# A change to a kernel

A Trainium2 kernel in raw Bass. Each change is traced through the code before it is run; then its result is given, and at the end why.

## The inputs

From the reference program:

~~~python
kernel_name = 'mk_recurrent_d1_jaxref_r2_c3c93b'
_drawn_inputs = setup_inputs
def setup_inputs(seed: int=0):
    np.random.seed(seed)
    _w = jnp.asarray
    def _L0_attn_setup():
        import jax, jax.numpy as jnp
        import numpy as np
        B, S, D, O = (8, 1024, 512, 512)
        key = jax.random.key(seed)
        k_in, k_a, k_bc = jax.random.split(key, 3)
        inputs = jax.random.normal(k_in, (B, S, D), dtype=jnp.float32)
        A = jax.random.uniform(k_a, (D,), minval=-0.99, maxval=0.99, dtype=jnp.float32)
        BC = jax.random.normal(k_bc, (D, O), dtype=jnp.float32) / D
        return {'inputs': inputs, 'A': A, 'BC': BC}
    _L0_attn_in = _L0_attn_setup()
    def _L0_ffn_setup():
        import jax, jax.numpy as jnp
        import numpy as np
        B, S, H, E = (2, 4096, 512, 8)
        SCALE = 0.5
        key = jax.random.key(seed)
        k1, k2 = jax.random.split(key)
        x = jax.random.normal(k1, (B, S, H), dtype=jnp.float32)
        gate_w = jax.random.normal(k2, (E, H), dtype=jnp.float32) * 0.02
        coeff = SCALE * (1.0 + 0.05 * jnp.arange(E, dtype=jnp.float32))
        expert_w = coeff[:, None, None] * jnp.eye(H, dtype=jnp.float32)
        return {'x': x, 'gate_w': gate_w, 'expert_w': expert_w}
    _L0_ffn_in = _L0_ffn_setup()
    _d = {'L0_attn_inputs': _L0_attn_in['inputs'], 'L0_attn_A': _L0_attn_in['A'], 'L0_attn_BC': _L0_attn_in['BC'], 'L0_ffn_gate_w': _L0_ffn_in['gate_w'], 'L0_ffn_expert_w': _L0_ffn_in['expert_w']}
    _x0 = _d['L0_attn_inputs']
    _d['L0_attn_inputs'] = jax.random.normal(jax.random.fold_in(jax.random.key(seed), 1), (4, 2048, 512), dtype=_x0.dtype)
    del _x0
    return _d
def setup_inputs(seed=0):
    import zlib
    import numpy as np
    out = dict(_drawn_inputs(seed))
    spreads = {}
    factors = {}
    for name, (base, spread) in spreads.items():
        noise = np.random.default_rng([zlib.crc32(name.encode()), seed]).standard_normal(out[name].shape)
        drawn = base * np.exp(spread * noise) if base else spread * noise
        out[name] = jnp.asarray(drawn.astype(out[name].dtype))
    for name, factor in factors.items():
        out[name] = (out[name] * factor).astype(out[name].dtype)
    return out
~~~

## The kernel

This version passes the check below. Parts that the changes do not touch are left out, as marked.

~~~python
from contextlib import ExitStack
import numpy as np
import concourse.bass as bass
from concourse import mybir
ALU = mybir.AluOpType
ACT = mybir.ActivationFunctionType
AX = mybir.AxisListType
F32 = mybir.dt.float32
F32R = mybir.dt.float32r
BF16 = mybir.dt.bfloat16
I32 = mybir.dt.int32
P = 128
EPS = 1e-5
def bass_recurrent_routed(nc, x_in, a_in, bc_in, gate_in, expert_in, out):
    BATCH, SEQ, D = x_in.shape
    E = gate_in.shape[0]
    O = bc_in.shape[1]
    TOKENS = BATCH * SEQ
    CH = D // P
    TPG = 2
    GT = TPG * P
    GROUPS = TOKENS // GT
    GPB = SEQ // GT
    BLOCKS = E * CH
    TILES = TOKENS // P + E - 1
    XR = 4
    WR = 2
    RR = 6
    OR = 3
    LOOPS = TILES // RR - 1
    PAD = 16
    ROW = D + O + PAD
    LINE = 16
    TROWS = E * TOKENS // P + 8
    FILL = 640
    PLANNED = -(-TILES // 16) * 16
    LATE = 2
    LAST = (GROUPS - 1) % 2
    EMPTY = TOKENS
    assert D == O and BLOCKS == GROUPS and CH == 4 and WR == 2 and GPB % 4 == 0 and GROUPS % 4 == 0
    rows = nc.dram_tensor("token_rows", (TOKENS, ROW), F32).ap()
    table = nc.dram_tensor("slot_table", (TROWS, P * LINE), I32).ap()
    table_flat = table.rearrange("r (q w) -> (r q) w", w=LINE)
    table_fill = table.rearrange("r q -> (r q)").rearrange("(p n f) -> p n f", p=P, f=FILL)
    x_flat = x_in.rearrange("b s d -> (b s) d")
    x_g = x_flat.rearrange("(g t p) d -> g p t d", p=P, t=TPG)
    rows_g = rows.rearrange("(g t p) d -> g p t d", p=P, t=TPG)
    out_flat = out.rearrange("b s d -> (b s) d")
    w_e = expert_in.rearrange("e (f p) c -> e f p c", p=P)
    with ExitStack() as ctx:
        def sb(name, shape, dt):
            return ctx.enter_context(nc.sbuf_tensor(name, shape, dt))
        def sem(name):
            return ctx.enter_context(nc.semaphore(name))
        w_hi = sb("w_hi", [P, BLOCKS, D], F32R)
        w_lo = sb("w_lo", [P, BLOCKS, D], F32R)
        bc_hi = sb("bc_hi", [P, CH, O], F32R)
        bc_lo = sb("bc_lo", [P, CH, O], F32R)
        gate_col = sb("gate_col", [P, CH, E], F32)
        a_col = sb("a_col", [P, CH], F32)
        split = sb("split", [P, 2, 2, CH * GT], F32R)
        xnt = sb("xnt", [P, CH, GT], F32)
        SIZES = {"x": XR * TPG * D, "hs": 2 * CH * GT, "s": 2 * TPG * (O + PAD), "w": WR * D}
        work = sb("work", [P, sum(SIZES.values())], F32)
        at = dict(zip(SIZES, np.cumsum([0, *SIZES.values()]).tolist()))
        def part(start, *shape):
            flat = work[:, start:start + int(np.prod(shape))]
            names = "abcd"[:len(shape)]
            if len(shape) == 1:
                return flat
            return flat.rearrange(f"p ({' '.join(names)}) -> p {' '.join(names)}", **dict(zip(names, shape)))
        x_sb = part(at["x"], XR, TPG, D)
        hs = part(at["hs"], 2, CH, GT)
        s_out = part(at["s"], 2, TPG, O + PAD)
        w_stage = part(at["w"], WR, D)
        hs_hi = [split[:, v, 0, :].rearrange("p (c n) -> p c n", c=CH) for v in range(2)]
        hs_lo = [split[:, v, 1, :].rearrange("p (c n) -> p c n", c=CH) for v in range(2)]
        gate_raw = work[0:E, at["hs"] + CH * GT:at["hs"] + CH * GT + D]
        bc_raw = part(at["s"], CH, O)
        empty_ids = part(at["x"] + (XR - 1) * TPG * D, FILL).bitcast(I32)
        row_sb = part(0, RR, ROW)
        xn2 = part(RR * ROW, 2, D)
        o_sb = part(RR * ROW + 2 * D, OR, O)
        plan_at = RR * ROW + 2 * D + OR * O
        slot_tok = part(plan_at, TILES).bitcast(I32)
        assert plan_at >= at["w"] and plan_at + TILES <= sum(SIZES.values())
        blk_f = part(0, P)
        blk_i = part(2 * TPG * D, P * LINE).bitcast(I32).rearrange("p (q w) -> p q w", w=LINE)
        past = part(2 * P, TILES, E)[0:1]
        e_row_f = part(2 * P + TILES * E, TILES)[0:1]
        j_row = part(2 * P + TILES * (E + 1), TILES)[0:1]
        SUMS = 2 * P + TILES * (E + 2)
        tile_i = part(SUMS, 2, E).bitcast(I32)
        tile_f = part(SUMS + 2 * E, E)
        tile_cum = part(SUMS + 3 * E, E)
        done = part(SUMS + 4 * E, E)
        done_n = part(SUMS + 5 * E, E)
        assert SUMS + 6 * E <= 2 * TPG * D
        x2_hi = [split[:, v, 0, 0:D] for v in range(2)]
        x2_lo = [split[:, v, 1, 0:D] for v in range(2)]
        ident = sb("ident", [P, P], F32)
        before = sb("before", [P, P], BF16)
# ... lines 103 to 129 left out
        def bank(name, n=1):
            return ctx.enter_context(nc.psum_tensor(name, [P, n, 512], F32))
        ps_xt = bank("ps_xt", 2)
        ps_s = bank("ps_s", 4)
        ps_gate = bank("ps_gate")
        ps_w = bank("ps_w")
# ... lines 136 to 143 left out
        x2_ps = [ps_xt[:, v, :] for v in range(2)]
        z_ps = [ps_s[:, v, :] for v in range(2)]
        g_ps = [ps_s[:, 2 + v, :] for v in range(2)]
        x_loaded = [sem(f"x_loaded{v}") for v in range(XR)]
        x_first = sem("x_first")
# ... lines 149 to 180 left out
        scan_done = sem("scan_done")
        hi_done = sem("hi_done")
        lo_done = sem("lo_done")
        s_done = sem("s_done")
        s_taken = sem("s_taken")
        mv_taken = sem("mv_taken")
        mv_free = sem("mv_free")
# ... lines 188 to 216 left out
        def rounds(U, it, c, ring):
            return (U // ring) * it + c // ring
        def wait(engine, semaphore, count):
            if not (isinstance(count, int) and count <= 0):
                engine.wait_ge(semaphore, count)
        def block_of(whole, e, c):
            f = c % CH
            return whole[:, bass.ds(CH * (e + c // CH), CH), f * P:(f + 1) * P]
        @block.sync
        def _(sp):
            def load_x(it, c):
                nc.sync.dma_start(x_sb[:, c % XR], x_g[4 * it + c]).then_inc(x_loaded[c % XR], 16)
            def next_x(it, c):
                sp.wait_ge(xt_done, 4 * it + c + 1)
                load_x(it, c + XR)
            def copy_x(it, c):
                nc.sync.dma_start(rows_g[4 * it + c][:, :, 0:D], x_g[4 * it + c]).then_inc(x_copied, 16)
            def store_x(it, c):
                sp.wait_ge(x_loaded[c % XR], 16 * (rounds(4, it, c, XR) + 1))
                nc.sync.dma_start(rows_g[4 * it + c][:, :, 0:D], x_sb[:, c % XR]).then_inc(x_stored[c % XR], 16)
            def store_s(it, c):
                sp.wait_ge(s_taken, TPG * (4 * it + c + 1))
                sp.wait_ge(mv_taken, 4 * it + c + 1)
                nc.sync.dma_start(rows_g[4 * it + c][:, :, D:D + O + PAD], s_out[:, c % 2]).then_inc(s_stored[c % 2], 16)
            def load_w(it, c):
                wait(sp, wt_done, 4 * it + c - WR + 1)
                nc.sync.dma_start(w_stage[:, c % WR], w_e[it + c // CH, c % CH]).then_inc(w_loaded[c % WR], 16)
            nc.sync.dma_start(x_sb[:, 0, 0], x_g[0][:, 0]).then_inc(x_first, 16)
            nc.sync.dma_start(x_sb[:, 0, 1:], x_g[0][:, 1:]).then_inc(x_loaded[0], 16)
            nc.sync.dma_start(gate_raw, gate_in).then_inc(gate_loaded, 16)
            with nc.allow_non_contiguous_dma(reason="512 decay factors, once"):
                nc.sync.dma_start(a_col[:, :], a_in.rearrange("(c p) -> p c", p=P)).then_inc(a_loaded, 16)
            load_x(0, 1)
# ... lines 250 to 259 left out
            sp.wait_ge(pad_ready, 1)
            with sp.Fori(0, GROUPS // 4 - 1) as it:
                for c in range(4):
                    next_x(it, c)
# ... lines 264 to 274 left out
            for t in range(TPG):
                sp.wait_ge(s_taken, TPG * (GROUPS - 1) + t + 1)
                nc.sync.dma_start(rows_g[GROUPS - 1][:, t, D:D + O + PAD], s_out[:, LAST, t]).then_inc(s_stored[LAST], 16)
        @block.gpsimd
        def _(pool):
# ... lines 280 to 291 left out
            nc.gpsimd.iota(j_col[:, :], [[0, 1]], base=0, channel_multiplier=1,
                           allow_small_or_imprecise_dtypes=True).then_inc(const_ready, 1)
            nc.gpsimd.iota(token_id[:, :, :, :], [[GT, 2], [P, TPG], [0, LINE]], base=-2 * GT,
                           channel_multiplier=1).then_inc(const_ready, 1)
            pool.wait_ge(const_ready, 11)
            nc.gpsimd.affine_select(out=ident[:, :], in_=ident[:, :], compare_op=ALU.not_equal, fill=1.0,
                                    base=0, pattern=[[-1, P]], channel_multiplier=1).then_inc(const_ready, 1)
            nc.gpsimd.affine_select(out=before[:, :], in_=before[:, :], compare_op=ALU.is_gt, fill=0.0,
                                    base=0, pattern=[[1, P]], channel_multiplier=-1).then_inc(const_ready, 1)
            pool.wait_ge(const_ready, 13)
            def add_identity(it, c):
                w = w_stage[:, c % WR, (c % CH) * P:(c % CH + 1) * P]
                pool.wait_ge(w_loaded[c % WR], 16 * (rounds(4, it, c, WR) + 1))
                nc.gpsimd.tensor_tensor(w, w, ident[:, :], ALU.add).then_inc(w_ready, 1)
            def count(it, c):
                pool.wait_ge(onehot_ready, 4 * it + c + 1)
                wait(pool, rank_done, 4 * it + c)
                wait(pool, seen_ready, 4 * it + c)
                nc.gpsimd.tensor_tensor(seen[:, (c + 1) % 2], seen[:, c % 2], onehot[:, c % 2],
                                        ALU.add).then_inc(seen_ready, 1)
            def low_part(it, c):
                pool.wait_ge(hi_done, 4 * it + c + 1)
                wait(pool, s_done, TPG * (4 * it + c - 1))
                nc.gpsimd.tensor_tensor(hs_lo[c % 2], hs[:, c % 2], hs_hi[c % 2],
                                        ALU.subtract).then_inc(lo_done, 1)
            def ids_of(u):
                return token_id[:, u].rearrange("p t w -> p (t w)")
            def next_ids(it, c):
                v = c % 2
                wait(pool, id_stored[v], 32 * rounds(4, it, c, 2))
                nc.gpsimd.tensor_tensor(ids_of(v), ids_of(v), id_step[:, 0:1].to_broadcast([P, TPG * LINE]),
                                        ALU.add).then_inc(id_ready, 1)
            def scatter_ids(it, c):
                u = c % 4
                pool.wait_ge(table_empty, 16)
                pool.wait_ge(id_ready, 4 * it + c + 1)
                pool.wait_ge(slot_ready, 4 * it + c + 1)
                for t in range(TPG):
                    nc.gpsimd.indirect_dma_start(
                        out=table_flat, out_offset=bass.IndirectOffsetOnAxis(ap=slot_id[:, u, t:t + 1], axis=0),
                        in_=token_id[:, c % 2, t], in_offset=None,
                        bounds_check=E * TOKENS - 1, oob_is_err=False).then_inc(id_stored[c % 2], 16)
            pool.wait_ge(bc_loaded, 16)
            nc.gpsimd.tensor_copy(bc_hi[:, CH - 1], bc_raw[:, CH - 1]).then_inc(bc_last_hi, 1)
            pool.wait_ge(bc_last_hi, 1)
            nc.gpsimd.tensor_tensor(bc_lo[:, CH - 1], bc_raw[:, CH - 1], bc_hi[:, CH - 1],
                                    ALU.subtract).then_inc(bc_lo_done, 1)
            add_identity(0, 0)
            pool.wait_ge(bc_lo_done, 2)
            nc.gpsimd.memset(s_out[:, :, :, O + 2:], 0.0).then_inc(pad_ready, 1)
            low_part(0, 0)
            next_ids(0, 0)
            add_identity(0, 1)
            def group(it, c, left=2):
                count(it, c)
                if left >= 1:
                    low_part(it, c + 1)
                    next_ids(it, c + 1)
                scatter_ids(it, c)
                if left >= 2:
                    add_identity(it, c + 2)
            for c in range(4):
                group(0, c)
            with pool.Fori(1, GROUPS // 4 - 1) as it:
                for c in range(4):
                    group(it, c)
            for c in range(GROUPS - 4, GROUPS):
                group(0, c, left=GROUPS - 1 - c)
            nc.gpsimd.iota(j_row, [[1, TILES]], base=0, channel_multiplier=0,
                           allow_small_or_imprecise_dtypes=True).then_inc(j_row_ready, 1)
            for v in range(2):
                pool.wait_ge(id_stored[v], 32 * (GROUPS // 2))
            pool.wait_ge(blk_row_ready, 1)
            nc.gpsimd.indirect_dma_start(
                out=blk_i[0:PLANNED].rearrange("p q w -> p (q w)"), out_offset=None, in_=table,
                in_offset=bass.IndirectOffsetOnAxis(ap=blk_row[0:PLANNED, 0:1], axis=0),
                bounds_check=TROWS - 1, oob_is_err=False).then_inc(blk_loaded, 16)
            def gather(it, c):
                u = c % RR
                n = RR * it + c
                if not isinstance(it, int):
                    pool.to_reg(n - RR + 1)
                pool.wait_ge(x_copied, 16 * (XR - 1))
                for v in range(XR):
                    pool.wait_ge(x_stored[v], 16 * (GROUPS // XR - (1 if v < XR - 1 else 0)))
                if isinstance(it, int) and n < RR:
                    pool.wait_ge(slot_tok_ready, 1)
                    tok = slot_tok[:, n:n + 1]
                else:
                    pool.wait_ge(tok_in_ready, n - RR + 1)
                    pool.wait_ge(o_ready, n - RR + 1)
                    tok = tok_in[:, u]
                nc.gpsimd.indirect_dma_start(
                    out=row_sb[:, u], out_offset=None, in_=rows,
                    in_offset=bass.IndirectOffsetOnAxis(ap=tok, axis=0),
                    bounds_check=TOKENS - 1, oob_is_err=False).then_inc(row_loaded[u], 16)
            def scatter(it, c):
                u = c % OR
                n = RR * it + c
                if not isinstance(it, int):
                    pool.to_reg(n + 1)
                pool.wait_ge(slot_tok_ready, 1)
                pool.wait_ge(tok_out_ready, n + 1)
                pool.wait_ge(o_ready, n + 1)
                nc.gpsimd.indirect_dma_start(
                    out=out_flat, out_offset=bass.IndirectOffsetOnAxis(ap=tok_out[:, u], axis=0),
                    in_=o_sb[:, u], in_offset=None,
                    bounds_check=TOKENS - 1, oob_is_err=False).then_inc(out_stored[u], 16)
            for v in range(2):
                pool.wait_ge(s_stored[v], 16 * (GROUPS // 2 + (TPG - 1 if v == LAST else 0)))
            for c in range(RR):
                gather(0, c)
            with pool.Fori(0, LOOPS) as it:
                for c in range(RR):
                    scatter(it, c)
                    gather(it, c + RR)
            for c in range(RR * LOOPS, TILES):
                scatter(0, c)
                if c + RR < TILES:
                    gather(0, c + RR)
            for u in range(OR):
                pool.wait_ge(out_stored[u], 16 * len(range(u, TILES, OR)))
        @block.scalar
        def _(act):
            def root(it, c):
                act.wait_ge(var_ready, 4 * it + c + 1)
                wait(act, shift_ready, 4 * it + c)
                nc.scalar.activation(std2[:, :], mv[:, c % 4, :, 1], ACT.Sqrt, bias=eps_col[:, 0:1],
                                     scale=4.0).then_inc(std_ready, 1)
            def normalise(it, c, t):
                if t == 0:
                    wait(act, x_stored[c % XR], 16 * (rounds(4, it, c, XR) - (1 if c % XR < XR - 1 else 0) + 1))
                    act.wait_ge(shift_ready, 4 * it + c + 1)
                xt = x_sb[:, c % XR, t]
                nc.scalar.activation(xt, xt, ACT.Identity, bias=shift[:, c % 2, t:t + 1],
                                     scale=mv[:, c % 4, t, 1:2]).then_inc(xn_ready, 1)
            def copy_tail(it, c):
                act.wait_ge(xt_done, 4 * it + c + 1)
                wait(act, score_done, 4 * it + c)
                nc.scalar.copy(xnt[:, CH // 2:], xt_ps[:, CH // 2:]).then_inc(xnt_tail, 1)
            def copy_head(it, c):
                act.wait_ge(scan_done, CH * (4 * it + c) + CH // 2)
                nc.scalar.copy(xnt[:, :CH // 2], xt_ps[:, :CH // 2]).then_inc(xnt_head, 1)
            def high_part(it, c):
                act.wait_ge(scan_done, CH * (4 * it + c + 1))
                wait(act, s_done, TPG * (4 * it + c - 1))
                nc.scalar.copy(hs_hi[c % 2], hs[:, c % 2]).then_inc(hi_done, 1)
            def block_high(it, c):
                act.wait_ge(wt_done, 4 * it + c + 1)
                nc.scalar.copy(block_of(w_hi, it, c), w_turned).then_inc(w_hi_done, 1)
            def take_s(it, c):
                v = c % 2
                wait(act, s_stored[v], 16 * rounds(4, it, c, 2))
                nc.scalar.copy(s_out[:, v, :, O:O + 2], mv[:, c % 4]).then_inc(mv_taken, 1)
                for t in range(TPG):
                    act.wait_ge(s_done, TPG * (4 * it + c) + t + 1)
                    nc.scalar.copy(s_out[:, v, t, 0:O], ps_s[:, 2 * v + t, :]).then_inc(s_taken, 1)
            act.wait_ge(const_ready, 13)
            nc.scalar.activation(warm[:, :], eps_col[:, 0:1], ACT.Sqrt).then_inc(root_loaded, 1)
            root(0, 0)
            act.wait_ge(gate_turned, 1)
            nc.scalar.copy(gate_col[:, :, :], gate_ps).then_inc(gate_ready, 1)
            normalise(0, 0, 0)
            normalise(0, 0, 1)
            root(0, 1)
            copy_tail(0, 0)
            copy_head(0, 0)
            act.wait_ge(bc_loaded, 16)
            nc.scalar.copy(bc_hi[:, :CH - 1], bc_raw[:, :CH - 1]).then_inc(bc_hi_done, 1)
            high_part(0, 0)
            normalise(0, 1, 0)
            normalise(0, 1, 1)
            def group(it, c, left=3, start=False):
                if left >= LATE:
                    block_high(it, c)
                if left >= 1:
                    copy_tail(it, c + 1)
                    copy_head(it, c + 1)
                if not start:
                    take_s(it, c - 1)
                if left >= 1:
                    high_part(it, c + 1)
                if start:
                    root(0, 2)
                if left >= 2:
                    normalise(it, c + 2, 0)
                if left >= 2:
                    normalise(it, c + 2, 1)
                if left >= 3:
                    root(it, c + 3)
            for c in range(4):
                group(0, c, start=(c == 0))
            with act.Fori(1, GROUPS // 4 - 1) as it:
                for c in range(4):
                    group(it, c)
            for c in range(GROUPS - 4, GROUPS):
                group(0, c, left=GROUPS - 1 - c)
            take_s(0, GROUPS - 1)
            for c in range(GROUPS - LATE, GROUPS):
                block_high(0, c)
            act.wait_ge(root_loaded, 1)
            nc.scalar.activation(warm[:, :], eps_col[:, 0:1], ACT.Silu).then_inc(silu_loaded, 1)
            def high_x2(it, c):
                act.wait_ge(x2_done, RR * it + c + 1)
                wait(act, z_done, RR * it + c - 1)
                nc.scalar.copy(x2_hi[c % 2], x2_ps[c % 2]).then_inc(x2_hi_done, 1)
            def silu(it, c):
                act.wait_ge(z_done, RR * it + c + 1)
                wait(act, prod_done, RR * it + c - 1)
                nc.scalar.activation(g_ps[c % 2], z_ps[c % 2], ACT.Silu).then_inc(silu_done, 1)
            def ids_in(it, c):
                wait(act, row_loaded[c % RR], 16 * rounds(RR, it, c, RR))
                nc.scalar.copy(tok_in[:, c % RR], slot_tok[:, bass.ds(RR * it + c, 1)]).then_inc(tok_in_ready, 1)
            def ids_out(it, c):
                wait(act, out_stored[c % OR], 16 * rounds(RR, it, c, OR))
                nc.scalar.copy(tok_out[:, c % OR], slot_tok[:, bass.ds(RR * it + c, 1)]).then_inc(tok_out_ready, 1)
            def tile(it, c, ahead=True):
                silu(it, c)
                high_x2(it, c + 2)
                ids_out(it, c)
                if ahead:
                    ids_in(it, c + RR)
            act.wait_ge(slot_tok_ready, 1)
            high_x2(0, 0)
            high_x2(0, 1)
            for c in range(RR):
                tile(0, c)
            with act.Fori(1, LOOPS) as it:
                for c in range(RR):
                    tile(it, c)
            for c in range(RR * LOOPS, TILES - 2):
                tile(0, c, ahead=c + RR < TILES)
            for c in range(TILES - 2, TILES):
                silu(0, c)
                ids_out(0, c)
        @block.vector
        def _(dve):
            U = GPB
            def statistics(it, c, start=False):
                if start:
                    dve.wait_ge(x_first, 16)
                else:
                    dve.wait_ge(x_loaded[c % XR], 16 * (rounds(U, it, c, XR) + 1))
                for t in range(TPG):
                    if start and t == 1:
                        dve.wait_ge(x_loaded[0], 16)
                    last = nc.vector.bn_stats(stats[:, t, :], x_sb[:, c % XR, t])
                last.then_inc(stats_done, 1)
            def variance(it, c):
                for t in range(TPG):
                    last = nc.vector.bn_aggr(mv[:, c % 4, t], stats[:, t, :])
                last.then_inc(var_ready, 1)
            def scan(it, c):
                n = U * it + c
                v = c % 2
                dve.wait_ge(xt_done, n + 1)
                wait(dve, lo_done, n - 1)
                wait(dve, scan_done, CH * n)
                for k in range(CH):
                    if k == CH // 2:
                        dve.wait_ge(xnt_tail, n + 1)
                    start = 0.0 if c % GPB == 0 else hs[:, 1 - v, k, GT - 1:GT]
                    nc.vector.tensor_tensor_scan(hs[:, v, k, :], a_col[:, k:k + 1].to_broadcast([P, GT]),
                                                 xt_ps[:, k, :], start, ALU.mult, ALU.add).then_inc(scan_done, 1)
            def deviation(it, c, step):
# ... lines 557 to 569 left out
                elif step == 3:
                    dve.wait_ge(dev_step, 4 * n + 3)
                    nc.vector.reciprocal(m[:, :, 1], std[:, :]).then_inc(dev_step, 1)
                else:
                    dve.wait_ge(dev_step, 4 * n + 4)
                    wait(dve, xn_ready, TPG * (n - 1))
                    nc.vector.scalar_tensor_tensor(shift[:, c % 2], m[:, :, 0], -1.0, m[:, :, 1], ALU.mult,
                                                   ALU.mult).then_inc(shift_ready, 1)
            def place(it, c, step):
                n = U * it + c
                u = c % 4
                if step == 0:
                    dve.wait_ge(rank_done, n + 1)
                    nc.vector.tensor_tensor(placed[:, :, :], rank_ps, onehot[:, c % 2], ALU.mult).then_inc(gate_step, 1)
                else:
                    dve.wait_ge(gate_step, 4 * n + 4)
                    wait(dve, id_stored[c % 2], 32 * (rounds(U, it, c, 2) - 1))
                    with nc.allow_low_precision(reason="one whole number below 2**24 and zeros: the sum is exact"):
                        nc.vector.tensor_reduce(slot_id[:, u], placed[:, :, :], AX.X, ALU.add).then_inc(slot_ready, 1)
            def route(it, c, ahead, behind=True):
# ... lines 590 to 621 left out
            def block_low(it, c):
                n = U * it + c
                dve.wait_ge(w_hi_done, n + 1)
                nc.vector.tensor_tensor(block_of(w_lo, U // CH * it, c), w_turned, block_of(w_hi, U // CH * it, c),
                                        ALU.subtract).then_inc(w_lo_done, 1)
# ... lines 627 to 635 left out
            dve.wait_ge(bc_hi_done, 1)
            nc.vector.tensor_tensor(bc_lo[:, :CH - 1], bc_raw[:, :CH - 1], bc_hi[:, :CH - 1],
                                    ALU.subtract).then_inc(bc_lo_done, 1)
            route(0, 0, False, behind=False)
            def group(it, c, left=3, start=False):
                if left >= 1:
                    scan(it, c + 1)
                if start:
                    statistics(0, 2)
                    dve.wait_ge(stats_done, 3)
                    variance(0, 2)
                if left == 0:
                    place(it, c, 0)
                    place(it, c, 1)
                if left >= LATE:
                    block_low(it, c)
                if start:
                    for step in range(5):
                        deviation(0, 2, step)
                if left >= 3:
                    statistics(it, c + 3)
                    dve.wait_ge(stats_done, U * it + c + 4)
                    wait(dve, mv_taken, U * it + c)
                    dve.sem_inc(mv_free, 1)
                    variance(it, c + 3)
                if left >= 1:
                    route(it, c + 1, left >= 3)
            for c in range(GPB):
                group(0, c, start=(c == 0))
            with dve.Fori(1, BATCH - 1) as b:
                for c in range(GPB):
                    group(b, c)
            for c in range(GROUPS - GPB, GROUPS):
                group(0, c, left=GROUPS - 1 - c)
            def step(ins, k):
                ins.then_inc(plan_step, 1)
                dve.wait_ge(plan_step, k)
# ... lines 673 to 690 left out
            nc.vector.tensor_scalar(e_row[:, :], e_row_f[:, :], float(E - 1), None, ALU.min).then_inc(e_row_ready, 1)
            for c in range(GROUPS - LATE, GROUPS - 1):
                block_low(0, c)
            dve.wait_ge(blk_loaded, 16)
# ... lines 695 to 697 left out
            block_low(0, GROUPS - 1)
            def normalise(it, c):
                row = row_sb[:, c % RR]
                dve.wait_ge(row_loaded[c % RR], 16 * (rounds(RR, it, c, RR) + 1))
                wait(dve, x2_done, RR * it + c - 1)
                nc.vector.tensor_scalar(xn2[:, c % 2], row[:, 0:D], row[:, D + O:D + O + 1], row[:, D + O + 1:D + O + 2],
                                        ALU.subtract, ALU.mult).then_inc(xn2_ready, 1)
            def low_x2(it, c):
                dve.wait_ge(x2_hi_done, RR * it + c + 1)
                nc.vector.tensor_tensor(x2_lo[c % 2], x2_ps[c % 2], x2_hi[c % 2],
                                        ALU.subtract).then_inc(x2_lo_done, 1)
            def product(it, c):
                dve.wait_ge(silu_done, RR * it + c + 1)
                wait(dve, out_stored[c % OR], 16 * rounds(RR, it, c, OR))
                nc.vector.tensor_tensor(o_sb[:, c % OR], row_sb[:, c % RR, D:D + O], g_ps[c % 2],
                                        ALU.mult).then_inc(prod_done, 1)
            def residual(it, c):
                dve.wait_ge(prod_done, RR * it + c + 1)
                nc.vector.tensor_tensor(o_sb[:, c % OR], o_sb[:, c % OR], row_sb[:, c % RR, 0:D],
                                        ALU.add).then_inc(o_ready, 1)
            def tile(it, c, ahead=3):
                if ahead >= 3:
                    normalise(it, c + 3)
                if ahead >= 2:
                    low_x2(it, c + 2)
                product(it, c)
                residual(it, c)
            normalise(0, 0)
            normalise(0, 1)
            low_x2(0, 0)
            normalise(0, 2)
            low_x2(0, 1)
            for c in range(RR):
                tile(0, c)
            with dve.Fori(1, LOOPS) as it:
                for c in range(RR):
                    tile(it, c)
            for c in range(RR * LOOPS, TILES):
                tile(0, c, ahead=TILES - 1 - c)
        @block.tensor
        def _(pe):
            pe.wait_ge(const_ready, 13)
            def turn_x(it, c):
                wait(pe, scan_done, CH * (4 * it + c))
                wait(pe, xnt_head, 4 * it + c)
                for t in range(TPG):
                    pe.wait_ge(xn_ready, TPG * (4 * it + c) + t + 1)
                    for k in range(CH):
                        last = nc.tensor.transpose(xt_ps[:, k, t * P:(t + 1) * P],
                                                   x_sb[:, c % XR, t, k * P:(k + 1) * P], ident[:, :])
                last.then_inc(xt_done, 1)
            def scores(it, c):
                pe.wait_ge(xnt_tail, 4 * it + c + 1)
                pe.wait_ge(xnt_head, 4 * it + c + 1)
                wait(pe, slot_ready, 4 * it + c - 1)
                wait(pe, onehot_ready, 4 * it + c)
                for t in range(TPG):
                    for k in range(CH):
                        last = nc.tensor.matmul(score_ps[:, t], xnt[:, k, t * P:(t + 1) * P], gate_col[:, k],
                                                start=(k == 0), stop=(k == CH - 1))
                last.then_inc(score_done, 1)
            def ranks(it, c):
                pe.wait_ge(onehot_ready, 4 * it + c + 1)
                wait(pe, seen_ready, 4 * it + c)
                wait(pe, slot_ready, 4 * it + c)
                nc.tensor.matmul(rank_ps, ones[:, :], e_base[:, :, :], start=True, stop=False)
                for i in range(TPG):
                    nc.tensor.matmul(rank_ps, ones[:, :], seen[:, c % 2, i].unsqueeze(1).to_broadcast([P, TPG, E]),
                                     start=False, stop=False)
                for t in range(1, TPG):
                    for i in range(t):
                        nc.tensor.matmul(rank_ps[:, t], ones[:, :], onehot[:, c % 2, i], start=False, stop=False)
                last = nc.tensor.matmul(rank_ps, before[:, :], onehot[:, c % 2], start=False, stop=True)
                last.then_inc(rank_done, 1)
            def turn_w(it, c):
                pe.wait_ge(w_ready, 4 * it + c + 1)
                wait(pe, w_lo_done, 4 * it + c)
                for k in range(CH):
                    last = nc.tensor.transpose(w_ps[:, k * P:(k + 1) * P],
                                               w_stage[:, c % WR, k * P:(k + 1) * P], ident[:, :])
                last.then_inc(wt_done, 1)
            def product_hi(it, c, t):
                v = c % 2
                if t == 0:
                    pe.wait_ge(hi_done, 4 * it + c + 1)
                    wait(pe, s_taken, TPG * (4 * it + c - 1))
                for k in range(CH):
                    left = hs_hi[v][:, k, t * P:(t + 1) * P]
                    nc.tensor.matmul(ps_s[:, 2 * v + t], left, bc_hi[:, k], start=(k == 0), stop=False)
                    nc.tensor.matmul(ps_s[:, 2 * v + t], left, bc_lo[:, k], start=False, stop=False)
            def product_lo(it, c, t):
                v = c % 2
                pe.wait_ge(lo_done, 4 * it + c + 1)
                for k in range(CH):
                    last = nc.tensor.matmul(ps_s[:, 2 * v + t], hs_lo[v][:, k, t * P:(t + 1) * P], bc_hi[:, k],
                                            start=False, stop=(k == CH - 1))
                last.then_inc(s_done, 1)
            def keep_warm(idle_bank, times):
                for _ in range(times):
                    nc.tensor.transpose(idle_bank[:, 0:P], ident[:, :], ident[:, :])
            keep_warm(ps_s[:, 3], 4)
            pe.wait_ge(gate_loaded, 16)
            for k in range(CH):
                last = nc.tensor.transpose(gate_ps[:, k], gate_raw[:, k * P:(k + 1) * P], ident[0:E, 0:E])
            last.then_inc(gate_turned, 1)
            keep_warm(ps_s[:, 3], 17)
            turn_x(0, 0)
            keep_warm(ps_s[:, 3], 28)
            pe.wait_ge(gate_ready, 1)
            scores(0, 0)
            turn_w(0, 0)
            turn_x(0, 1)
            pe.wait_ge(bc_lo_done, 2)
            def group(it, c, turned=False, weights=True):
                if not turned:
                    turn_x(it, c + 1)
                product_hi(it, c, 0)
                product_hi(it, c, 1)
                scores(it, c + 1)
                ranks(it, c)
                product_lo(it, c, 0)
                product_lo(it, c, 1)
                if weights:
                    turn_w(it, c + 1)
            for c in range(4):
                group(0, c, turned=(c == 0))
            with pe.Fori(1, GROUPS // 4 - 1) as it:
                for c in range(4):
                    group(it, c)
            for c in range(GROUPS - 4, GROUPS - 1):
                group(0, c, weights=c + 1 < GROUPS - LATE)
            ranks(0, GROUPS - 1)
            product_hi(0, GROUPS - 1, 0)
            pe.wait_ge(seen_ready, GROUPS)
            pe.wait_ge(slot_ready, GROUPS)
            for i in range(TPG):
                last = nc.tensor.matmul(count_ps, ones[:, :], seen[:, GROUPS % 2, i], start=(i == 0),
                                        stop=(i == TPG - 1))
            last.then_inc(count_done, 1)
            product_lo(0, GROUPS - 1, 0)
            product_hi(0, GROUPS - 1, 1)
            product_lo(0, GROUPS - 1, 1)
            for c in range(GROUPS - LATE, GROUPS):
                turn_w(0, c)
                keep_warm(x2_ps[0], 13)
            pe.wait_ge(blk_f_ready, 1)
            nc.tensor.transpose(slot_ps[:, 0:PLANNED], blk_f[0:PLANNED], ident[0:PLANNED, 0:PLANNED]).then_inc(slot_turned, 1)
            keep_warm(x2_ps[0], 46)
            def turn_x2(it, c):
                v = c % 2
                pe.wait_ge(xn2_ready, RR * it + c + 1)
                wait(pe, x2_lo_done, RR * it + c - 1)
                for k in range(CH):
                    last = nc.tensor.transpose(x2_ps[v][:, k * P:(k + 1) * P], xn2[:, v, k * P:(k + 1) * P],
                                               ident[:, :])
                last.then_inc(x2_done, 1)
            def expert(it, c, e):
                v = c % 2
                pe.wait_ge(x2_lo_done, RR * it + c + 1)
                wait(pe, silu_done, RR * it + c - 1)
                for k in range(CH):
                    hi, lo = x2_hi[v][:, k * P:(k + 1) * P], x2_lo[v][:, k * P:(k + 1) * P]
                    wh, wl = w_hi[:, e * CH + k], w_lo[:, e * CH + k]
                    nc.tensor.matmul(z_ps[v], hi, wh, start=(k == 0), stop=False)
                    nc.tensor.matmul(z_ps[v], hi, wl, start=False, stop=False)
                    last = nc.tensor.matmul(z_ps[v], lo, wh, start=False, stop=(k == CH - 1))
                last.then_inc(z_done, 1)
            def tile(it, c, ahead=True):
                e = nc.tensor.value_load(e_row[0:1, bass.ds(RR * it + c, 1)], min_val=0, max_val=E - 1)
                if ahead:
                    turn_x2(it, c + 1)
                expert(it, c, e)
            pe.wait_ge(e_row_ready, 1)
            pe.wait_ge(w_lo_done, BLOCKS)
            turn_x2(0, 0)
            for c in range(RR):
                tile(0, c)
            with pe.Fori(1, LOOPS) as it:
                for c in range(RR):
                    tile(it, c)
            for c in range(RR * LOOPS, TILES):
                tile(0, c, ahead=c + 1 < TILES)
_INS = ["L0_attn_inputs", "L0_attn_A", "L0_attn_BC", "L0_ffn_gate_w", "L0_ffn_expert_w"]
def kernel(**inputs):
    import numpy as _np
    import concourse.bacc as _bacc
    from concourse import mybir as _mybir
    from concourse.bass_utils import run_bass_kernel_spmd as _run
    nc = _bacc.Bacc("TRN2", target_bir_lowering=False, num_devices=1)
    arrays, args = {}, []
    for name in _INS:
        a = _np.ascontiguousarray(inputs[name])
        arrays[f"in_{name}_dram"] = a
        args.append(nc.dram_tensor(f"in_{name}_dram", a.shape, _mybir.dt.from_np(a.dtype), kind="ExternalInput").ap())
    shape = inputs["L0_attn_inputs"].shape
    out = nc.dram_tensor("out_0_dram", shape, _mybir.dt.float32, kind="ExternalOutput").ap()
    bass_recurrent_routed(nc, *args, out)
    r = _run(nc, [arrays], core_ids=[0])
    return r.results[0]["out_0_dram"]
~~~

## The check

Each version is built for the chip and then run in the instruction-level simulator with its race detector on. The run must end, and the outputs must be finite and agree with the reference within bounds. A version can fail by a data race, a semaphore race, a deadlock, NaN or inf, wrong values, a read of memory that it has not written, or a refusal by the build. The simulator fills memory that was never written with NaN and refuses most reads of bytes that still belong to an earlier tile.

## Change 1, to the kernel above

~~~diff
--- before.py
+++ after.py
@@ -35,6 +35,8 @@
     FILL = 640
     PLANNED = -(-TILES // 16) * 16
     LATE = 2
+    PARTS = 6
+    SHIFT = GROUPS - 1 - PARTS
     LAST = (GROUPS - 1) % 2
     EMPTY = TOKENS
     assert D == O and BLOCKS == GROUPS and CH == 4 and WR == 2 and GPB % 4 == 0 and GROUPS % 4 == 0
@@ -350,13 +352,30 @@
                 scatter_ids(it, c)
                 if left >= 2:
                     add_identity(it, c + 2)
+            def late_group(c, left):
+                count(0, c)
+                if left >= 1:
+                    next_ids(0, c + 1)
+                scatter_ids(0, c)
+                if left >= 1:
+                    low_part(0, c + 1)
+                if left >= 2:
+                    add_identity(0, c + 2)
             for c in range(4):
                 group(0, c)
-            with pool.Fori(1, GROUPS // 4 - 1) as it:
+            with pool.Fori(1, GROUPS // 4 - 2) as it:
                 for c in range(4):
                     group(it, c)
-            for c in range(GROUPS - 4, GROUPS):
-                group(0, c, left=GROUPS - 1 - c)
+            for c in range(GROUPS - 8, SHIFT + 1):
+                group(0, c)
+            for c in range(SHIFT + 1, GROUPS - 2):
+                late_group(c, left=GROUPS - 1 - c)
+            count(0, GROUPS - 2)
+            next_ids(0, GROUPS - 1)
+            scatter_ids(0, GROUPS - 2)
+            count(0, GROUPS - 1)
+            scatter_ids(0, GROUPS - 1)
+            low_part(0, GROUPS - 1)
             nc.gpsimd.iota(j_row, [[1, TILES]], base=0, channel_multiplier=0,
                            allow_small_or_imprecise_dtypes=True).then_inc(j_row_ready, 1)
             for v in range(2):
@@ -481,11 +500,27 @@
                     root(it, c + 3)
             for c in range(4):
                 group(0, c, start=(c == 0))
-            with act.Fori(1, GROUPS // 4 - 1) as it:
+            def late_group(c, left):
+                if left >= LATE:
+                    block_high(0, c)
+                if left >= 1:
+                    copy_tail(0, c + 1)
+                    copy_head(0, c + 1)
+                if left >= 2:
+                    normalise(0, c + 2, 0)
+                    normalise(0, c + 2, 1)
+                if left >= 3:
+                    root(0, c + 3)
+                take_s(0, c - 1)
+                if left >= 1:
+                    high_part(0, c + 1)
+            with act.Fori(1, GROUPS // 4 - 2) as it:
                 for c in range(4):
                     group(it, c)
-            for c in range(GROUPS - 4, GROUPS):
-                group(0, c, left=GROUPS - 1 - c)
+            for c in range(GROUPS - 8, SHIFT + 1):
+                group(0, c)
+            for c in range(SHIFT + 1, GROUPS):
+                late_group(c, left=GROUPS - 1 - c)
             take_s(0, GROUPS - 1)
             for c in range(GROUPS - LATE, GROUPS):
                 block_high(0, c)
@@ -821,22 +856,49 @@
                     turn_w(it, c + 1)
             for c in range(4):
                 group(0, c, turned=(c == 0))
-            with pe.Fori(1, GROUPS // 4 - 1) as it:
+            with pe.Fori(1, GROUPS // 4 - 2) as it:
                 for c in range(4):
                     group(it, c)
-            for c in range(GROUPS - 4, GROUPS - 1):
-                group(0, c, weights=c + 1 < GROUPS - LATE)
+            for c in range(GROUPS - 8, SHIFT):
+                group(0, c)
+            def product_part(c, part):
+                t = part // 2 if part < 4 else part - 4
+                if part == 4 or part == 5:
+                    product_lo(0, c, t)
+                    return
+                if part == 0:
+                    pe.wait_ge(hi_done, c + 1)
+                    pe.wait_ge(s_taken, TPG * (c - 1))
+                for k in range(CH // 2 * (part % 2), CH // 2 * (part % 2 + 1)):
+                    left = hs_hi[c % 2][:, k, t * P:(t + 1) * P]
+                    nc.tensor.matmul(ps_s[:, 2 * (c % 2) + t], left, bc_hi[:, k], start=(k == 0), stop=False)
+                    nc.tensor.matmul(ps_s[:, 2 * (c % 2) + t], left, bc_lo[:, k], start=False, stop=False)
+            def late_group(c, begin):
+                turn_x(0, c + 1)
+                for u in range(begin, begin + 4):
+                    product_part(u // PARTS, u % PARTS)
+                scores(0, c + 1)
+                ranks(0, c)
+                product_part((begin + 4) // PARTS, (begin + 4) % PARTS)
+                if c + 1 < GROUPS - LATE:
+                    turn_w(0, c + 1)
+            for c in range(SHIFT, GROUPS - 1):
+                late_group(c, PARTS * SHIFT + (PARTS - 1) * (c - SHIFT))
             ranks(0, GROUPS - 1)
-            product_hi(0, GROUPS - 1, 0)
+            product_hi(0, GROUPS - 2, 0)
             pe.wait_ge(seen_ready, GROUPS)
             pe.wait_ge(slot_ready, GROUPS)
             for i in range(TPG):
                 last = nc.tensor.matmul(count_ps, ones[:, :], seen[:, GROUPS % 2, i], start=(i == 0),
                                         stop=(i == TPG - 1))
             last.then_inc(count_done, 1)
-            product_lo(0, GROUPS - 1, 0)
-            product_hi(0, GROUPS - 1, 1)
-            product_lo(0, GROUPS - 1, 1)
+            product_hi(0, GROUPS - 2, 1)
+            product_lo(0, GROUPS - 2, 0)
+            product_lo(0, GROUPS - 2, 1)
+            for t in range(TPG):
+                product_hi(0, GROUPS - 1, t)
+            for t in range(TPG):
+                product_lo(0, GROUPS - 1, t)
             for c in range(GROUPS - LATE, GROUPS):
                 turn_w(0, c)
                 keep_warm(x2_ps[0], 13)
~~~

### Trace

**Step 1. The diff, hunk by hunk.**
- Constants: SEQ 2048 and BATCH 4 give TOKENS 8192, GT 256, GROUPS 32, GPB 8. New: PARTS = 6, SHIFT = 32 - 1 - 6 = 25.
- gpsimd: Fori(1, 7) becomes Fori(1, 6). Groups 24 and 25 are unrolled with the `group` body as before, 26 to 29 run through late_group, and 30 and 31 are written out. Touches hs_lo, token_id, seen, w_stage; lo_done, id_ready, seen_ready, id_stored, w_ready.
- scalar: the same loop bounds, then late_group for 26 to 31. root and normalise move ahead of take_s. Touches mv, std2, x_sb, s_out, hs_hi; std_ready, xn_ready, mv_taken, s_taken, hi_done.
- tensor: group 24 is plain, late_group runs for 25 to 30 with products cut into six parts and lagging, and the tail has products 30 and 31. Touches ps_s banks 0 to 3; s_done, xt_done, score_done, rank_done, wt_done.
- vector and sync are unchanged.

**Step 2. Loop coverage.** The old Fori(1, 7) with range(28, 32) after it fixes an exclusive end: groups 4 to 27. Fori(1, 6) covers 4 to 23. Pool then does 24, 25; 26..29; 30; 31. ACT does 24, 25; 26..31. PE does 24; 25..30; then the tail. No group is missed or doubled.

**Step 3. Are the PE parts complete and in order?** begin = 150 + 5*(c - 25).
- c=25: units 150..153 are (25, 0..3), then 154 is (25,4).
- c=26: (25,5), (26,0), (26,1), (26,2), then (26,3).
- c=27: (26,4), (26,5), (27,0), (27,1), then (27,2).
- c=28: (27,3), (27,4), (27,5), (28,0), then (28,1).
- c=29: (28,2..5), then (29,0).
- c=30: (29,1..4), then 179 = (29,5).

Groups 30 and 31 follow in the tail. Each t starts with start=True at k=0 (parts 0 and 2), and product_lo stops it. The bank is 2*(c%2)+t, so two open groups sit in different banks and no start flag clears another group's bits. This closes.

**Step 4. Reuse of ps_s, hs_hi and hs_lo.** Part 0 waits `pe.wait_ge(s_taken, TPG * (c - 1))`, which is take_s of group c-2 and covers both t banks. high_part(n) and low_part(n) wait s_done 2(n-1), the products of n-2. scan(n) waits lo_done n-1, which is low_part(n-2). The lag does not weaken these waits, as all are by count and s_done still rises in group order, t 0 then 1.

**Step 5. Can PE late groups starve for hi parts?** At PE c=26, (26,0) needs hi_done 27. high_part(26) is in ACT's plain group(25), after take_s(24), and product 24 is complete in PE group 24. At c=27, (27,0) needs hi_done 28. That is high_part(27), the last item of ACT late_group(26), so PE progress rests on ACT passing through late_group(26). That body is run next.

**Step 6. ACT late_group(26), left = 5.**
- block_high(26): wt_done 27, from turn_w(26) in PE late_group(25). Met.
- copy_tail(27): xt_done 28, from turn_x(27) in PE late_group(26). That needs scan_done 108, xnt_head 27 and xn_ready 56; scan(26), copy_head(26) and normalise(27) all belong to group 25 on their engines. Met.
- copy_head(27): scan_done 110, half of scan(27), the first item of DVE group 26, with lo_done 26 from low_part(25). Met.
- normalise(28): shift_ready 29, and x_stored for slot 0. deviation and route are partly left out, but their variance(28) belongs to DVE group 25.
- root(29): `act.wait_ge(var_ready, 4 * it + c + 1)` = 30.
- take_s(25) comes only after that.

**Step 7. Who raises var_ready to 30?** variance(n) increments it once. The printed calls are variance(0, 2) at the start and variance(it, c + 3) in DVE group(c); those for groups 0 and 1 are presumably in the left-out lines before the groups. Value 30 is variance(29), in DVE group(26), left = 5. Its lines are `dve.wait_ge(stats_done, U * it + c + 4)`, then `wait(dve, mv_taken, U * it + c)`, then variance. The final DVE loop passes it=0, c=26, so the wait is mv_taken >= 26.

**Step 8. What is mv_taken then?** The only printed increment is in take_s: `nc.scalar.copy(s_out[:, v, :, O:O + 2], mv[:, c % 4]).then_inc(mv_taken, 1)`. Group(c) performs take_s(c-1). After plain group(25), take_s(0..24) have run, so mv_taken = 25. The 26th increment is take_s(25), which late_group(26) places behind root(29).

**Step 9. Is the wait real or slack?** variance(29) writes mv slot 29 % 4 = 1, and take_s(25) reads slot 25 % 4 = 1. The wait protects that reuse with four slots. In the plain group, take_s(c-1) stands before root(c+3), so the count is reached. In late_group the order is reversed, and the cycle is: ACT root(29) waits for variance(29); DVE waits for mv_taken 26; that comes from take_s(25), queued behind root(29) on ACT. The Trainium skill's architecture overview gives each engine its own instruction stream with its own program counter, synchronised only through semaphores, and its PSUM page calls ScalarE's queue strict FIFO. The later copy therefore cannot pass the blocked activation.

**Step 10. Could a left-out line break the cycle?** It would need another increment of mv_taken or var_ready. An extra mv_taken would let variance overwrite a live mv slot, an extra var_ready would let root read its slot before variance has written it, and the printed counts agree exactly with one per group. The left-out parts of route come after this wait in DVE group(26), so they are not reached.

**Step 11. The remaining places.**
- Pool late_group puts low_part after scatter_ids. low_part(27) needs hi_done 28, which is also stuck behind ACT. It makes no cycle by itself.
- The tail products on PE wait lo_done 31 and 32. Pool issues low_part(30) in late_group(29), before count(30), and low_part(31) at its end. count_ps needs only seen_ready 32 and slot_ready 32, whose producers come before low_part(31). No second cycle is found there.
- The new operands are the old matmul slices in the same banks and are legal. SBUF does not grow.

**Step 12. Forecast.** Coverage, part order and bank reuse hold. The certain fault, met on every schedule, is the ACT/DVE cycle at group 26: ACT waits var_ready 30 while DVE waits mv_taken 26 with 25 reached. PE and Pool then stall behind hi_done 28. No printed change produces a race or a bad value earlier. The run is expected to stop in deadlock.

Verdict before the run: it deadlocks (chance of passing: 3 in 100).

### Result

The version deadlocked.

~~~text
DeadlockException: Deadlock detected!
simulate(): machine quiescent with 5 timeline(s) still parked — deadlock:
  Core 0: DVE waits for ACT, ACT waits for DVE.
  The program has branches, so an instruction said to be still to come may never run.
  Core 0: DVE is stuck at I-2879 (EventSemaphore, just before kernel.py:577): mv_taken (Sem155) is 25 and must be >= 26. ACT I-1294 (TensorCopy, kernel.py:464) would add 1, but comes 2 instructions after I-1291, where ACT is stuck; 6 more instructions would add to it.
  Core 0: ACT is stuck at I-1291 (EventSemaphore, just before kernel.py:438): var_ready (Sem143) is 29 and must be >= 30. DVE I-2881 (BNStatsAggregate, kernel.py:577) would add 1, but comes 2 instructions after I-2879, where DVE is stuck; 2 more instructions would add to it.
  Core 0: PL is stuck at I-520 (RegisterMove, just before kernel.py:332): slot_ready (Sem162) is 26 and must be >= 27. DVE I-2890 (TensorReduce, kernel.py:623) would add 1, but comes 8 instructions after I-2879, where DVE is stuck; 5 more instructions would add to it.
  Core 0: SP is stuck at I-146 (EventSemaphore, just before kernel.py:242): s_taken (Sem154) is 50 and must be >= 52. ACT I-1296 (TensorCopy, kernel.py:467) would add 1, but comes 3 instructions after I-1291, where ACT is stuck; 13 more instructions would add to it.
  Core 0: PE is stuck at I-4233 (EventSemaphore, just before kernel.py:874): hi_done (Sem151) is 27 and must be >= 28. ACT I-1301 (TensorCopy, kernel.py:457) would add 1, but comes 6 instructions after I-1291, where ACT is stuck; 4 more instructions would add to it.
~~~

## Trying a fix

Steps 7 to 9 found it: ACT's `root(0, 29)` holds at var_ready 29 of 30, DVE at mv_taken 25 of 26. The repair must issue `take_s(0, c - 1)` before `root(0, c + 3)`. Moving only root keeps normalise early and the mv slot guarded.

~~~diff
--- before.py
+++ after.py
@@ -510,9 +510,9 @@
                     normalise(0, c + 2, 0)
                     normalise(0, c + 2, 1)
-                if left >= 3:
-                    root(0, c + 3)
                 take_s(0, c - 1)
                 if left >= 1:
                     high_part(0, c + 1)
+                if left >= 3:
+                    root(0, c + 3)
             with act.Fori(1, GROUPS // 4 - 2) as it:
                 for c in range(4):
~~~

`take_s(0, 25)` needs s_done 52, which PE reaches in late_group(26) without root(29); its mv copy then releases variance(29). The same holds for root(30) and root(31), since units (26,5) and (27,5) precede the scores of their PE groups. No count changes. The main remaining risk is the left-out SP tail: normalise still precedes take_s, so a store_x queued behind a store_s could form a cycle the first hid. A pass is likely. Chance of passing: 83 in 100.

The patched version passed the check.

The pass confirms that the cycle is gone; the patched version was not run on a chip. The patch cures the fault but adds more order than needed: root now also stands behind both `ps_s` copies and `high_part`, so the change's early root is given up. The mv copy alone had to come first, not the whole of `take_s` as the try says; splitting it out of `take_s` might keep root early, but the copy's wait on `s_stored` rests on left-out SP lines. The risk named for the left-out SP lines was a guess, and no cycle showed there.

## Why change 1 failed

The rule that decides the case: an engine must not wait for a count whose producer, on another engine, waits, directly or through further engines, for an increment still queued behind that first wait. It comes from the order of the code on each engine and the message; the skill pages add that engines run their own instruction streams and synchronise through semaphores. Before the change, `take_s(it, c - 1)` stood before `root(it, c + 3)`. On a chip the failing version would hang too (not run), since no later ACT instruction can supply the count.

The trace in hindsight. The forecast was right, and steps 7 to 9 decided it.

Step 12 is false in "PE and Pool then stall behind hi_done 28". PE does, but Pool is parked at `slot_ready` 26 of 27, in `scatter_ids(0, 26)`, which precedes `low_part(0, 27)`. That increment comes from DVE, 8 instructions after its blocked wait.

Step 6 on `normalise(28)`, step 7 on the first variances and step 10 on extra increments leaned on left-out lines. The message settles them: ACT got past `normalise(28)`, and both counts stand as reckoned. Step 11 found no second fault, and the patched version's pass showed none.

To carry over. When a change reorders two calls on one engine's queue and the call that now comes first waits, list every semaphore that the call now behind it raises, and check whether the awaited producer needs one of them, directly or through other engines, with counts for the first changed group.
